# A change to a kernel

A Trainium2 kernel in Tile for eight cores. Each change is traced through the code before it is run; then its result is given, and at the end why.

## The inputs

From the reference program:

~~~python
kernel_name = 'mk_adaln_d1_jaxref_r4_1923bd'
~~~

The reference program's inputs, by name, type and shape, before any split over the cores:

~~~text
L0_attn_x: bfloat16 [2, 2048, 256]
L0_attn_Wq: bfloat16 [2, 128, 256]
L0_attn_Wk: bfloat16 [128, 256]
L0_attn_Wv: bfloat16 [128, 256]
L0_attn_Wo: bfloat16 [256, 256]
L0_ffn_Wg: bfloat16 [256, 8]
L0_ffn_bg: bfloat16 [8]
L0_ffn_Wt: bfloat16 [256, 1]
L0_ffn_bt: bfloat16 [1]
L0_ffn_W1: bfloat16 [8, 256, 1024]
L0_ffn_b1: bfloat16 [8, 1024]
L0_ffn_W2: bfloat16 [8, 1024, 256]
L0_ffn_b2: bfloat16 [8, 256]
L0_c: bfloat16 [2, 256]
L0_wmod: bfloat16 [256, 1536]
~~~

## The kernel

This version passes the check below.

~~~python
from contextlib import ExitStack
import numpy as np
import ml_dtypes
import concourse.bass as bass
from concourse import mybir
BF = mybir.dt.bfloat16
F32 = mybir.dt.float32
ACT = mybir.ActivationFunctionType
OP = mybir.AluOpType
AX = mybir.AxisListType
PSUM = bass.MemoryType.PSUM
NOSYNC = mybir.DependencyInfo(mybir.DependencyClass.NoSync, mybir.DependencyReason.DATA)
SYNC = mybir.DependencyInfo(mybir.DependencyClass.Sync, mybir.DependencyReason.DATA)
def input_shard_spec():
    return {"L0_attn_x": ("core_a", None, None), "L0_c": ("core_a", None)}
def _tables():
    hs = 128
    i = np.arange(hs // 2)
    theta = 10000.0 ** (-4.0 * i.astype(np.float32) / hs)
    tab = np.zeros((4, 128, 3, 512), np.float32)
    p = np.arange(128)
    for j in range(4):
        t = (512 * np.arange(4)[:, None] + 4 * p[None, :] + j).reshape(-1)
        ang = t[None, :].astype(np.float32) * theta[:, None].astype(np.float32)
        cos, sin = np.cos(ang), np.sin(ang)
        tab[j, 0::2, 0], tab[j, 1::2, 0] = cos, cos
        tab[j, 0::2, 1], tab[j, 1::2, 1] = -sin, sin
        for jp in range(4):
            tab[j, :, 2, jp * 128:(jp + 1) * 128] = (4 * p[:, None] + jp) <= (4 * p[None, :] + j)
    eye = np.eye(128, dtype=np.float32)
    swap = eye.reshape(128, 64, 2)[:, :, ::-1].reshape(128, 128)
    ident = np.concatenate([eye, swap], axis=1)
    bf = ml_dtypes.bfloat16
    return tab.reshape(4, 128, 1536).astype(bf), ident.astype(bf)
def kernel(tc, ins, outs):
    nc = tc.nc
    out = outs[0]
    x = ins["L0_attn_x"]
    tab_np, ident_np = _tables()
    tab_d = nc.inline_tensor(tab_np, name="ropemask")
    ident_d = nc.inline_tensor(ident_np, name="identswap")
    j = nc.sync.partition_id() % 4
    es = ExitStack()
    with es:
        cst = es.enter_context(tc.sbuf_pool(name="cst", bufs=1))
        sm = es.enter_context(tc.sbuf_pool(name="sm", bufs=2))
        ps = es.enter_context(tc.tile_pool(name="ps", bufs=1, space=PSUM))
        def big(name):
            return ps.tile([128, 4, 256], F32, name=name, tag="S", bufs=2)
        def mid(shape, dt, name):
            return ps.tile(shape, dt, name=name, tag="O", bufs=2)
        def misc(shape, dt, name):
            return ps.tile(shape, dt, name=name, tag="misc", bufs=2)
        es.enter_context(tc.manual_schedule())
        b4 = (nc.vector.partition_id() // 4) * 4
        nc.scalar.preload_act_table_set("natural_log_exp_and_others")
        cT = cst.tile([128, 2], BF, name="cT")
        ident = cst.tile([128, 256], BF, name="ident")
        wmod = cst.tile([128, 2, 1536], BF, name="wmod")
        wmv = ins["L0_wmod"].rearrange("(t p) n -> p t n", p=128)
        wq = cst.tile([128, 4, 256], BF, name="wq")
        xt = cst.tile([128, 4, 256], BF, name="xt")
        tab = cst.tile([128, 3, 512], BF, name="tab")
        wo = cst.tile([128, 2, 256], BF, name="wo")
        wgt = cst.tile([128, 2, 9], BF, name="wgt")
        bgt = cst.tile([1, 9], BF, name="bgt")
        b1r = cst.tile([64, 128], BF, name="b1r")
        b2t = cst.tile([8, 256], BF, name="b2t")
        xv = x[0].rearrange("(s p k) d -> p s k d", s=4, p=128, k=4)
        nc.scalar.dma_start(out=ident[:], in_=ident_d[:, :])
        nc.scalar.dma_start(out=wq[:, 2, :], in_=ins["L0_attn_Wk"][:, :])
        nc.scalar.dma_start(out=wq[:, 3, :], in_=ins["L0_attn_Wv"][:, :])
        for a in range(2):
            nc.sync.dma_start(out=xt[:, 2 * a:2 * a + 2, :],
                              in_=xv[:, 2 * a:2 * a + 2, bass.ds(j, 1), :].rearrange("p s k d -> p s (k d)"))
        nc.sync.dma_start(out=wmod[:, :, 0:512], in_=wmv[:, :, 0:512])
        nc.sync.dma_start(out=tab[:], in_=tab_d[bass.ds(j, 1), :, :].rearrange("o p n -> p (o n)"))
        nc.sync.dma_start(out=wmod[:, :, 512:1536], in_=wmv[:, :, 512:1536])
        nc.gpsimd.dma_start(out=cT[:], in_=ins["L0_c"].rearrange("o (t p) -> p (o t)", p=128))
        nc.gpsimd.dma_start(out=wq[:, 0:2, :], in_=ins["L0_attn_Wq"].rearrange("h k d -> k h d"))
        epst = cst.tile([128, 1], F32, name="epst")
        nc.vector.memset(epst[:], 1e-5)
        nhalf = cst.tile([128, 1], F32, name="nhalf")
        nc.gpsimd.memset(nhalf[:], -0.5)
        ee = cst.tile([128, 18], F32, name="ee")
        nc.gpsimd.memset(ee[:], float(np.e))
        ones = cst.tile([128, 128], BF, name="ones")
        nc.gpsimd.memset(ones[:], 1.0)
        Vc = cst.tile([128, 4, 4, 130], BF, name="Vc")
        nc.gpsimd.memset(Vc[:, :, :, 128:129], 1.0)
        nc.gpsimd.dma_start(out=wgt[:, :, 0:8], in_=ins["L0_ffn_Wg"].rearrange("(t p) n -> p t n", p=128))
        nc.gpsimd.dma_start(out=wgt[:, :, 8:9], in_=ins["L0_ffn_Wt"].rearrange("(t p) n -> p t n", p=128))
        nc.gpsimd.dma_start(out=bgt[:, 0:8], in_=ins["L0_ffn_bg"].rearrange("(o e) -> o e", o=1))
        nc.gpsimd.dma_start(out=bgt[:, 8:9], in_=ins["L0_ffn_bt"].rearrange("(o e) -> o e", o=1))
        nc.gpsimd.dma_start(out=wo[:], in_=ins["L0_attn_Wo"].rearrange("(t p) n -> p t n", p=128))
        nc.gpsimd.dma_start(out=b1r[:], in_=ins["L0_ffn_b1"].rearrange("e (f p) -> (e f) p", p=128))
        nc.gpsimd.dma_start(out=b2t[:], in_=ins["L0_ffn_b2"][:, :])
        W1 = [cst.tile([128, 2, 1024], BF, name=f"w1_{e}") for e in range(8)]
        W2 = [cst.tile([128, 8, 256], BF, name=f"w2_{e}") for e in range(8)]
        def load_w1(e):
            return nc.sync.dma_start(out=W1[e][:], in_=ins["L0_ffn_W1"][e].rearrange("(t p) f -> p t f", p=128))
        def load_w2(e):
            return nc.sync.dma_start(out=W2[e][:], in_=ins["L0_ffn_W2"][e].rearrange("(t p) d -> p t d", p=128))
        idn = ident[:, 0:128]
        swp = ident[:, 128:256]
        Kc = cst.tile([128, 4, 4, 128], BF, name="Kc")
        qT = cst.tile([128, 4, 2, 128], BF, name="qT")
        kv = [cst.tile([128, 256], BF, name=f"kv{s}") for s in range(4)]
        evr = [cst.tile([128, 8, 256], BF, name=f"evr{s}") for s in range(4)]
        fin = [cst.tile([128, 8, 256], BF, name=f"fin{s}") for s in range(4)]
        res = [cst.tile([128, 256], BF, name=f"res{s}") for s in range(4)]
        x1 = cst.tile([128, 4, 256], F32, name="x1")
        h2T = [cst.tile([128, 2, 256], BF, name=f"h2T{a}") for a in range(2)]
        acc = cst.tile([128, 4, 256], F32, name="acc")
        cc = es.enter_context(tc.collective(
            replica_groups=[list(range(8))],
            shared_outs=[t[:] for t in evr] + [t[:] for t in fin], sems=8))
        ce = sm.tile([128, 2], F32, name="ce")
        nc.scalar.activation(ce[:], cT[:], ACT.Exp, scale=-1.0)
        nc.vector.tensor_scalar_add(ce[:], ce[:], 1.0)
        nc.vector.reciprocal(ce[:], ce[:])
        sc = cst.tile([128, 2], BF, name="sc")
        nc.vector.tensor_mul(sc[:], cT[:], ce[:])
        wT = cst.tile([128, 2, 7, 128], BF, name="wT")
        def transpose_w(ws, lo, dt):
            pw = ps.tile([128, 4, 128], BF, name="pw", tag="S", bufs=2)
            for i, w in enumerate(ws):
                nc.tensor.transpose(pw[:, i, :], wq[:, w if w < 4 else w - 4, dt * 128:(dt + 1) * 128], idn if w < 4 else swp)
            nc.scalar.copy(out=wT[:, dt, lo:lo + len(ws), :], in_=pw[:, 0:len(ws), :])
        for dt in range(2):
            transpose_w((2, 6, 3), 0, dt)
        modc = cst.tile([128, 12], F32, name="modc")
        def mod_cols(cols):
            pm = misc([128, 8], F32, "pm")
            for i, col in enumerate(cols):
                for t in range(2):
                    nc.tensor.matmul(pm[:, i:i + 1], lhsT=wmod[:, t, col:col + 128], rhs=sc[:, t:t + 1],
                                     start=(t == 0), stop=(t == 1))
            return pm
        mv = cst.tile([128, 4, 2], F32, name="mv")
        lv = cst.tile([128, 4], F32, name="lv")
        rstd = cst.tile([128, 4], F32, name="rstd")
        xn = cst.tile([128, 4, 256], BF, name="xn")
        hT = [cst.tile([128, 2, 256], BF, name=f"hT{a}") for a in range(2)]
        def rope_mm(wi, wsi, a, tag="S"):
            pk = ps.tile([128, 2, 256], F32, name="pk", tag=tag, bufs=2)
            for v, w in enumerate((wi, wsi)):
                for dt in range(2):
                    nc.tensor.matmul(pk[:, v, :], lhsT=wT[:, dt, w, :], rhs=hT[a][:, dt, :], start=(dt == 0), stop=(dt == 1))
            return pk
        def rope_mul(pk, a):
            ra = sm.tile([128, 256], BF, name="ra")
            rb = sm.tile([128, 256], BF, name="rb")
            nc.vector.tensor_mul(ra[:], pk[:, 0, :], tab[:, 0, a * 256:(a + 1) * 256])
            nc.vector.tensor_mul(rb[:], pk[:, 1, :], tab[:, 1, a * 256:(a + 1) * 256])
            return ra, rb
        sts = [None] * 4
        def ln_stats(s):
            sts[s] = sm.tile([128, 6], F32, name="st", bufs=4)
            nc.vector.bn_stats(out=sts[s][:], in_=xt[:, s, :])
        def ln_rstd(a):
            for s in (2 * a, 2 * a + 1):
                nc.vector.bn_aggr(out=mv[:, s, :], in_=sts[s][:])
            sl = slice(2 * a, 2 * a + 2)
            nc.scalar.activation(lv[:, sl], mv[:, sl, 1], ACT.Ln, bias=epst[:])
            nc.scalar.activation(rstd[:, sl], lv[:, sl], ACT.Exp, scale=-0.5)
        def ln_apply(a):
            for s in (2 * a, 2 * a + 1):
                nc.vector.tensor_scalar(out=xn[:, s, :], in0=xt[:, s, :], scalar1=mv[:, s, 0:1],
                                        scalar2=rstd[:, s:s + 1], op0=OP.subtract, op1=OP.mult)
        def h_transpose(a):
            pt = mid([128, 2, 256], BF, "pt")
            for i in range(2):
                for dt in range(2):
                    nc.tensor.transpose(pt[:, dt, i * 128:(i + 1) * 128], xn[:, 2 * a + i, dt * 128:(dt + 1) * 128], idn)
            return pt
        def h_evac(a, pt):
            nc.scalar.activation(hT[a][:, 0, :], pt[:, 0, :], ACT.Identity, bias=modc[:, 0:1], scale=modc[:, 2:3])
            nc.vector.tensor_scalar(out=hT[a][:, 1, :], in0=pt[:, 1, :], scalar1=modc[:, 3:4], scalar2=modc[:, 1:2],
                                    op0=OP.mult, op1=OP.add)
        def v_mm(a):
            pv = misc([128, 2, 128], F32, "pv")
            for i in range(2):
                for dt in range(2):
                    nc.tensor.matmul(pv[:, i, :], lhsT=hT[a][:, dt, i * 128:(i + 1) * 128], rhs=wT[:, dt, 2, :],
                                     start=(dt == 0), stop=(dt == 1))
            return pv
        triggers = []
        def send_kv(a, pk, pv):
            for i in range(2):
                nc.scalar.copy(out=kv[2 * a + i][:, 128:256], in_=pv[:, i, :])
            ra, rb = rope_mul(pk, a)
            for i in range(2):
                s = 2 * a + i
                nc.vector.tensor_add(kv[s][:, 0:128], ra[:, i * 128:(i + 1) * 128], rb[:, i * 128:(i + 1) * 128])
                inc = cc.remote_dma_broadcast_einops(evr[s][:], kv[s][:], remote_sem=cc.sems[s], repeat="R p f -> S p R f")
                triggers.append(cc.last_trigger)
                cc.wait_inc(cc.sems[s], inc, acquire=[evr[s][:]])
        def q_rope(a, h, pq):
            ra, rb = rope_mul(pq, a)
            nc.vector.tensor_add(qT[:, 2 * a:2 * a + 2, h, :], ra[:].rearrange("p (s t) -> p s t", s=2),
                                 rb[:].rearrange("p (s t) -> p s t", s=2))
        gt = cst.tile([128, 4], F32, name="gt")
        gu = cst.tile([128, 4], F32, name="gu")
        gc = cst.tile([128, 4], F32, name="gc")
        wog = cst.tile([128, 2, 256], BF, name="wog")
        dg = cst.tile([128, 2, 128], BF, name="dg")
        woT = cst.tile([128, 2, 256], BF, name="woT")
        gbb = cst.tile([128, 256], BF, name="gbb")
        b1T = cst.tile([128, 64], F32, name="b1T")
        b2g = cst.tile([8, 256], BF, name="b2g")
        ln_stats(0)
        ln_stats(1)
        ln_rstd(0)
        for dt in range(2):
            transpose_w((0, 1, 4, 5), 3, dt)
        ln_apply(0)
        pm = mod_cols((0, 128, 256, 384))
        pt = h_transpose(0)
        ln_stats(2)
        nc.vector.tensor_copy(modc[:, 0:2], pm[:, 0:2])
        nc.vector.tensor_scalar_add(modc[:, 2:4], pm[:, 2:4], 1.0)
        h_evac(0, pt)
        ln_stats(3)
        ln_rstd(1)
        pk = rope_mm(0, 1, 0)
        pv = v_mm(0)
        send_kv(0, pk, pv)
        pq = rope_mm(3, 5, 0)
        pm = mod_cols((768, 896, 1024, 1152, 512, 640, 1280, 1408))
        pb1 = misc([128, 64], BF, "pb1")
        nc.tensor.transpose(pb1[:], b1r[:], ident[0:64, 0:64])
        ln_apply(1)
        pt = h_transpose(1)
        q_rope(0, 0, pq)
        h_evac(1, pt)
        pk = rope_mm(0, 1, 1)
        nc.scalar.copy(out=b1T[:], in_=pb1[:])
        nc.vector.tensor_copy(gc[:], pm[:, 4:8])
        nc.vector.tensor_copy(modc[:, 4:6], pm[:, 0:2])
        nc.vector.tensor_scalar_min(gu[:], gc[:], -0.25)
        nc.vector.tensor_scalar_add(modc[:, 6:8], pm[:, 2:4], 1.0)
        nc.vector.scalar_tensor_tensor(out=gt[:], in0=gc[:], scalar=0.25, in1=gu[:], op0=OP.max, op1=OP.subtract)
        nc.vector.scalar_tensor_tensor(out=gt[:], in0=gc[:], scalar=0.0, in1=gt[:], op0=OP.is_ge, op1=OP.mult)
        nc.vector.tensor_add(gc[:], gt[:], gu[:])
        for t in range(2):
            nc.scalar.mul(wog[:, t, :], wo[:, t, :], gc[:, t:t + 1])
        pv = v_mm(1)
        send_kv(1, pk, pv)
        for t in range(2):
            nc.scalar.mul(dg[:, t, :], idn, gc[:, 2 + t:3 + t])
        pq = rope_mm(4, 6, 0)
        q_rope(0, 1, pq)
        pq = [rope_mm(3, 5, 1, "O"), rope_mm(4, 6, 1, "O")]
        po = misc([128, 2, 256], BF, "po")
        for h in range(2):
            for t in range(2):
                nc.tensor.transpose(po[:, h, t * 128:(t + 1) * 128], wog[:, t, h * 128:(h + 1) * 128], idn)
        nc.scalar.copy(out=woT[:], in_=po[:])
        pg = misc([128, 256], F32, "pg")
        for t in range(2):
            nc.tensor.matmul(pg[:, t * 128:(t + 1) * 128], lhsT=ones[:], rhs=dg[:, t, :], start=True, stop=True)
        nc.scalar.copy(out=gbb[:], in_=pg[:])
        for e in range(8):
            for d in (load_w1(e), load_w2(e)):
                tc.add_manual_dep(d.ins, triggers[-1].ins.name, SYNC, reason="weights behind kv exchange")
        def copy_kv(s):
            src = evr[s][:, bass.ds(b4, 4), :]
            nc.vector.tensor_copy(Kc[:, s], src[:, :, 0:128])
            nc.vector.tensor_copy(Vc[:, s, :, 0:128], src[:, :, 128:256])
        mk = tab[:, 2, :].rearrange("p (a t) -> p a t", a=4)
        def scores(s, g):
            pS = big("pS")
            for jp in range(4):
                nc.tensor.matmul(pS[:, jp, :], lhsT=Kc[:, g, jp, :], rhs=qT[:, s].rearrange("p h t -> p (h t)"),
                                 start=True, stop=True)
            P = sm.tile([128, 4, 2, 128], BF, name="P", bufs=4)
            nc.scalar.activation(P[:].rearrange("p a h t -> p a (h t)"), pS[:], ACT.Exp, scale=float(128 ** -0.5))
            return P
        def mask(s, g, P):
            if g == s:
                for h in range(2):
                    nc.vector.tensor_mul(P[:, :, h, :], P[:, :, h, :], mk)
        def values(s, g, pO, P):
            for h in range(2):
                for jp in range(4):
                    nc.tensor.matmul(pO[:, h, 0:129], lhsT=P[:, jp, h, :], rhs=Vc[:, g, jp, 0:129],
                                     start=(g == 0 and jp == 0 and h == 0), stop=(g == s and jp == 3),
                                     skip_group_check=True)
        def post(s, pO):
            On = sm.tile([128, 2, 128], BF, name="On")
            rl = sm.tile([128, 2], F32, name="rl")
            nc.vector.reciprocal(rl[:], pO[:, :, 128])
            nc.vector.tensor_mul(On[:], pO[:, :, 0:128], rl[:].unsqueeze(2).to_broadcast([128, 2, 128]))
            yield
            pOT = misc([128, 256], BF, "pOT")
            for h in range(2):
                nc.tensor.transpose(pOT[:, h * 128:(h + 1) * 128], On[:, h, :], idn)
            OT = sm.tile([128, 256], BF, name="OT")
            nc.vector.tensor_copy(OT[:], pOT[:])
            yield
            py = misc([128, 256], F32, "py")
            for h in range(2):
                nc.tensor.matmul(py[:], lhsT=OT[:, h * 128:(h + 1) * 128], rhs=woT[:, h, :], start=(h == 0), stop=(h == 1))
            nc.vector.tensor_add(x1[:, s, :], py[:], xt[:, s, :])
            st = sm.tile([128, 6], F32, name="st", bufs=4)
            m2 = sm.tile([128, 2], F32, name="m2")
            rs2 = sm.tile([128, 1], F32, name="rs2")
            nc.vector.bn_stats(out=st[:], in_=x1[:, s, :])
            nc.vector.bn_aggr(out=m2[:], in_=st[:])
            nc.gpsimd.tensor_scalar_add(rs2[:], m2[:, 1:2], 1e-5)
            nc.gpsimd.tensor_tensor(rs2[:], rs2[:], nhalf[:, 0:1], op=OP.pow)
            yield
            yield
            xn2 = sm.tile([128, 256], BF, name="xn2")
            nc.vector.tensor_scalar(out=xn2[:], in0=x1[:, s, :], scalar1=m2[:, 0:1], scalar2=rs2[:],
                                    op0=OP.subtract, op1=OP.mult)
            yield
            ph = misc([128, 256], BF, "ph")
            for t in range(2):
                nc.tensor.transpose(ph[:, t * 128:(t + 1) * 128], xn2[:, t * 128:(t + 1) * 128], idn)
            hs = slice((s % 2) * 128, (s % 2 + 1) * 128)
            nc.scalar.activation(h2T[s // 2][:, 0, hs], ph[:, 0:128], ACT.Identity, bias=modc[:, 4:5], scale=modc[:, 6:7])
            nc.vector.tensor_scalar(out=h2T[s // 2][:, 1, hs], in0=ph[:, 128:256], scalar1=modc[:, 7:8], scalar2=modc[:, 5:6],
                                    op0=OP.mult, op1=OP.add)
            if s % 2:
                yield
                yield from router(s // 2)
        ww = cst.tile([128, 4, 8], F32, name="ww")
        def router(a):
            pl = misc([128, 2, 16], F32, "pl")
            for i in range(2):
                for t in range(2):
                    nc.tensor.matmul(pl[:, i, 0:9], lhsT=h2T[a][:, t, i * 128:(i + 1) * 128], rhs=wgt[:, t, :],
                                     start=(t == 0), stop=False)
                nc.tensor.matmul(pl[:, i, 0:9], lhsT=ones[0:1, :], rhs=bgt[:], start=False, stop=True)
            lg = sm.tile([128, 2, 9], F32, name="lg")
            mx = sm.tile([128, 2], F32, name="mx")
            nc.vector.tensor_reduce(out=mx[:], in_=pl[:, :, 0:8], axis=AX.X, op=OP.max)
            nc.vector.tensor_tensor(lg[:, :, 0:8], pl[:, :, 0:8], mx[:].unsqueeze(2).to_broadcast([128, 2, 8]), op=OP.subtract)
            nc.vector.tensor_scalar_mul(lg[:, :, 8:9], pl[:, :, 8:9], -1.0)
            ex = sm.tile([128, 2, 9], F32, name="ex")
            if a == 0:
                nc.scalar.activation(ex[:], lg[:], ACT.Exp)
            else:
                nc.gpsimd.tensor_tensor(ex[:], ee[:].rearrange("p (a b) -> p a b", a=2), lg[:], op=OP.pow)
                yield
                yield
            yield
            w = ww[:, 2 * a:2 * a + 2, :]
            ssum = sm.tile([128, 2, 2], F32, name="ssum")
            nc.vector.tensor_reduce(out=ssum[:, 0, :], in_=ex[:, :, 0:8], axis=AX.X, op=OP.add)
            nc.vector.tensor_scalar(out=ssum[:, 1, :], in0=ex[:, :, 8], scalar1=8.0, scalar2=8.0, op0=OP.mult, op1=OP.add)
            nc.vector.reciprocal(ssum[:], ssum[:])
            nc.vector.tensor_mul(w, ex[:, :, 0:8], ssum[:, 0, :].unsqueeze(2).to_broadcast([128, 2, 8]))
            nc.vector.tensor_sub(w, w, ssum[:, 1, :].unsqueeze(2).to_broadcast([128, 2, 8]))
            nc.vector.tensor_scalar_max(w, w, 0.0)
            wsum = sm.tile([128, 2], F32, name="wsum")
            wz = sm.tile([128, 2], F32, name="wz")
            nc.vector.tensor_reduce(out=wsum[:], in_=w, axis=AX.X, op=OP.add)
            nc.vector.tensor_single_scalar(wz[:], wsum[:], 0.0, op=OP.is_equal)
            nc.vector.tensor_add(wsum[:], wsum[:], wz[:])
            nc.vector.reciprocal(wsum[:], wsum[:])
            nc.vector.tensor_mul(w, w, wsum[:].unsqueeze(2).to_broadcast([128, 2, 8]))
            wwb = sm.tile([128, 2, 8], BF, name="wwb")
            nc.vector.tensor_copy(wwb[:], w)
            yield
            wwT = sm.tile([8, 256], BF, name="wwT")
            pwt = misc([8, 256], BF, "pwt")
            for i in range(2):
                nc.tensor.transpose(pwt[:, i * 128:(i + 1) * 128], wwb[:, i, :], idn)
            nc.vector.tensor_copy(wwT[:], pwt[:])
            yield
            for i in range(2):
                s = 2 * a + i
                pb = misc([128, 256], F32, "pb")
                nc.tensor.matmul(pb[:], lhsT=wwT[:, i * 128:(i + 1) * 128], rhs=b2g[:], start=True, stop=True)
                nc.vector.tensor_add(acc[:, s, :], pb[:], x1[:, s, :])
        active = []
        def step():
            for g in list(active):
                try:
                    next(g)
                except StopIteration:
                    active.remove(g)
        H1 = {}
        def layer1(a, e, between=lambda: None):
            h1 = sm.tile([128, 8, 256], BF, name="h1", bufs=3)
            H1[a, e] = h1
            for q in range(2):
                p1 = big("p1")
                for f4 in range(4):
                    f = q * 4 + f4
                    for t in range(2):
                        nc.tensor.matmul(p1[:, f4, :], lhsT=W1[e][:, t, f * 128:(f + 1) * 128], rhs=h2T[a][:, t, :],
                                         start=(t == 0), stop=(t == 1))
                for f4 in range(4):
                    f = q * 4 + f4
                    nc.scalar.activation(h1[:, f, :], p1[:, f4, :], ACT.Gelu_apprx_tanh,
                                         bias=b1T[:, e * 8 + f:e * 8 + f + 1])
                between()
        def layer2(a, e):
            for i in range(2):
                s = 2 * a + i
                p2 = mid([128, 256], F32, "p2")
                for f in range(8):
                    nc.tensor.matmul(p2[:], lhsT=H1[a, e][:, f, i * 128:(i + 1) * 128], rhs=W2[e][:, f, :],
                                     start=(f == 0), stop=(f == 7))
                dst = acc[:, s, :] if e < 7 else res[s][:]
                nc.vector.scalar_tensor_tensor(out=dst, in0=p2[:], scalar=ww[:, s, e:e + 1], in1=acc[:, s, :],
                                               op0=OP.mult, op1=OP.add)
                if e == 7:
                    inc = cc.remote_dma_broadcast_einops(fin[s][:], res[s][:], remote_sem=cc.sems[4 + s],
                                                         repeat="R p f -> S p R f")
                    cc.wait_inc(cc.sems[4 + s], inc, acquire=[fin[s][:]])
                    nc.sync.dma_start(
                        out=out[:, s * 512:(s + 1) * 512, :].rearrange("b (p k) d -> p b (k d)", k=4),
                        in_=fin[s][:].rearrange("p (b k) d -> p b (k d)", b=2))
        def scale_w2(e):
            nc.vector.tensor_mul(W2[e][:], W2[e][:], gbb[:].unsqueeze(1).to_broadcast([128, 8, 256]))
        units = [(s, g) for s in range(4) for g in range(s + 1)]
        copy_kv(0)
        pOs = {}
        Pt = {0: scores(*units[0])}
        copy_kv(1)
        Pt[1] = scores(*units[1])
        for h in range(2):
            q_rope(1, h, pq[h])
        for u, (s, g) in enumerate(units):
            if u in (1, 2):
                copy_kv(u + 1)
            mask(s, g, Pt[u])
            if u + 2 < len(units):
                Pt[u + 2] = scores(*units[u + 2])
            step()
            if g == 0:
                pOs[s] = mid([128, 2, 256], F32, "pO")
            values(s, g, pOs[s], Pt.pop(u))
            if g == s:
                active.append(post(s, pOs[s]))
                next(active[-1])
            if u == 3:
                nc.vector.tensor_mul(b2g[:], b2t[:], gbb[0:8, :])
        seq = [(a, e) for a in range(2) for e in range(8)]
        layer1(*seq[0], between=step)
        scale_w2(0)
        for n in range(1, 16):
            layer1(*seq[n], between=step)
            layer2(*seq[n - 1])
            if seq[n][0] == 0:
                scale_w2(seq[n][1])
        layer2(*seq[15])
~~~

## The check

Each version is built for the chip and then run in the instruction-level simulator with its race detector on. The run must end, and the outputs must be finite and agree with the reference within bounds. A version can fail by a data race, a semaphore race, a deadlock, NaN or inf, wrong values, a read of memory that it has not written, or a refusal by the build. The simulator fills memory that was never written with NaN and refuses most reads of bytes that still belong to an earlier tile. Tile gives a tile its slot at its first write; tiles of one tag take their slots in the order in which the code first writes them, while other ready work may be reordered; a deadlock over slots is found when the kernel is built.

## Change 1, to the kernel above

~~~diff
--- before.py
+++ after.py
@@ -293,6 +293,7 @@
             nc.vector.reciprocal(rl[:], pO[:, :, 128])
             nc.vector.tensor_mul(On[:], pO[:, :, 0:128], rl[:].unsqueeze(2).to_broadcast([128, 2, 128]))
             yield
+            yield
             pOT = misc([128, 256], BF, "pOT")
             for h in range(2):
                 nc.tensor.transpose(pOT[:, h * 128:(h + 1) * 128], On[:, h, :], idn)
@@ -323,9 +324,6 @@
             nc.scalar.activation(h2T[s // 2][:, 0, hs], ph[:, 0:128], ACT.Identity, bias=modc[:, 4:5], scale=modc[:, 6:7])
             nc.vector.tensor_scalar(out=h2T[s // 2][:, 1, hs], in0=ph[:, 128:256], scalar1=modc[:, 7:8], scalar2=modc[:, 5:6],
                                     op0=OP.mult, op1=OP.add)
-            if s % 2:
-                yield
-                yield from router(s // 2)
         ww = cst.tile([128, 4, 8], F32, name="ww")
         def router(a):
             pl = misc([128, 2, 16], F32, "pl")
@@ -340,13 +338,9 @@
             nc.vector.tensor_tensor(lg[:, :, 0:8], pl[:, :, 0:8], mx[:].unsqueeze(2).to_broadcast([128, 2, 8]), op=OP.subtract)
             nc.vector.tensor_scalar_mul(lg[:, :, 8:9], pl[:, :, 8:9], -1.0)
             ex = sm.tile([128, 2, 9], F32, name="ex")
-            if a == 0:
-                nc.scalar.activation(ex[:], lg[:], ACT.Exp)
-            else:
-                nc.gpsimd.tensor_tensor(ex[:], ee[:].rearrange("p (a b) -> p a b", a=2), lg[:], op=OP.pow)
+            nc.gpsimd.tensor_tensor(ex[:], ee[:].rearrange("p (a b) -> p a b", a=2), lg[:], op=OP.pow)
+            for _ in range(3):
                 yield
-                yield
-            yield
             w = ww[:, 2 * a:2 * a + 2, :]
             ssum = sm.tile([128, 2, 2], F32, name="ssum")
             nc.vector.tensor_reduce(out=ssum[:, 0, :], in_=ex[:, :, 0:8], axis=AX.X, op=OP.add)
@@ -365,11 +359,13 @@
             wwb = sm.tile([128, 2, 8], BF, name="wwb")
             nc.vector.tensor_copy(wwb[:], w)
             yield
+            yield
             wwT = sm.tile([8, 256], BF, name="wwT")
             pwt = misc([8, 256], BF, "pwt")
             for i in range(2):
                 nc.tensor.transpose(pwt[:, i * 128:(i + 1) * 128], wwb[:, i, :], idn)
             nc.vector.tensor_copy(wwT[:], pwt[:])
+            yield
             yield
             for i in range(2):
                 s = 2 * a + i
@@ -384,21 +380,24 @@
                 except StopIteration:
                     active.remove(g)
         H1 = {}
-        def layer1(a, e, between=lambda: None):
-            h1 = sm.tile([128, 8, 256], BF, name="h1", bufs=3)
-            H1[a, e] = h1
+        def layer1_chunk(a, e, q):
+            if q == 0:
+                H1[a, e] = sm.tile([128, 8, 256], BF, name="h1", bufs=3)
+            h1 = H1[a, e]
+            p1 = big("p1")
+            for f4 in range(4):
+                f = q * 4 + f4
+                for t in range(2):
+                    nc.tensor.matmul(p1[:, f4, :], lhsT=W1[e][:, t, f * 128:(f + 1) * 128], rhs=h2T[a][:, t, :],
+                                     start=(t == 0), stop=(t == 1))
+            for f4 in range(4):
+                f = q * 4 + f4
+                nc.scalar.activation(h1[:, f, :], p1[:, f4, :], ACT.Gelu_apprx_tanh,
+                                     bias=b1T[:, e * 8 + f:e * 8 + f + 1])
+            step()
+        def layer1(a, e):
             for q in range(2):
-                p1 = big("p1")
-                for f4 in range(4):
-                    f = q * 4 + f4
-                    for t in range(2):
-                        nc.tensor.matmul(p1[:, f4, :], lhsT=W1[e][:, t, f * 128:(f + 1) * 128], rhs=h2T[a][:, t, :],
-                                         start=(t == 0), stop=(t == 1))
-                for f4 in range(4):
-                    f = q * 4 + f4
-                    nc.scalar.activation(h1[:, f, :], p1[:, f4, :], ACT.Gelu_apprx_tanh,
-                                         bias=b1T[:, e * 8 + f:e * 8 + f + 1])
-                between()
+                layer1_chunk(a, e, q)
         def layer2(a, e):
             for i in range(2):
                 s = 2 * a + i
@@ -433,6 +432,8 @@
             if u + 2 < len(units):
                 Pt[u + 2] = scores(*units[u + 2])
             step()
+            if u == 9:
+                layer1_chunk(0, 0, 0)
             if g == 0:
                 pOs[s] = mid([128, 2, 256], F32, "pO")
             values(s, g, pOs[s], Pt.pop(u))
@@ -442,10 +443,13 @@
             if u == 3:
                 nc.vector.tensor_mul(b2g[:], b2t[:], gbb[0:8, :])
         seq = [(a, e) for a in range(2) for e in range(8)]
-        layer1(*seq[0], between=step)
+        layer1_chunk(0, 0, 1)
+        active.append(router(0))
         scale_w2(0)
         for n in range(1, 16):
-            layer1(*seq[n], between=step)
+            layer1(*seq[n])
+            if n == 3:
+                active.append(router(1))
             layer2(*seq[n - 1])
             if seq[n][0] == 0:
                 scale_w2(seq[n][1])
~~~

### Trace

1. The diff in order.
- `post` gains a `yield` between `On` and `pOT` (tag `misc`).
- `post` loses `yield from router(s // 2)`, which ran for odd `s`.
- `router`: `ex` is always made by the gpsimd `pow`, from `ee` and `lg`, followed by three yields.
- `router`: one more yield after `wwb`, and one more after the `wwT` copy.
- `layer1` is split into `layer1_chunk(a, e, q)` (tag `S` for `p1`, tag `h1` made at `q == 0`), which always ends in `step()`.
- The unit loop issues `layer1_chunk(0, 0, 0)` at `u == 9`.
- The tail issues chunk `(0, 0, 1)`, then appends `router(0)`. `router(1)` is appended at `n == 3`, before `layer2(*seq[n - 1])`.

2. The new yield in `post`, and h2T for the early chunk. The units are (0,0), (1,0), (1,1), (2,0), (2,1), (2,2), (3,0), (3,1), (3,2), (3,3), numbered u = 0 to 9.
`post(0)` starts at u=0. u=1 does nothing, u=2 does `pOT`, u=3 does `py` and the statistics, u=4 nothing, u=5 `xn2`, and u=6 writes `h2T[0]` columns 0:128.
`post(1)` starts at u=2. u=3 does nothing, u=4 `pOT`, u=5 `py`, u=6 nothing, u=7 `xn2`, and u=8 writes `h2T[0]` columns 128:256.
Does chunk (0,0,0) read `h2T[0]` too soon? It comes after the `step()` of u=9, and both halves were written in the code by u=8. That place closes.

3. The other operands of that chunk. `W1[0]` is filled by `load_w1(0)`, and `b1T` by `nc.scalar.copy(out=b1T[:], in_=pb1[:])`; both are written earlier in the code. `p1` takes a slot of tag `S` after the scores of unit 9, which were issued at u=7 by `Pt[u + 2] = scores(*units[u + 2])`. The `S` tile before it has its reader, the Exp of `scores`, already written, so the slot can come free. `h1` is entered in `H1[0, 0]` at q=0 and found again at q=1. No fault here.

4. The gpsimd `pow` for a=0. `ee` is an SBUF F32 tile of 18 columns holding e, viewed as [128, 2, 9]; `lg` and `ex` are SBUF F32 [128, 2, 9]. No PSUM operand reaches GpSimd, which the Trainium skill's PSUM page says cannot access PSUM. `lg` comes from VectorE instructions that read `pl`. The operand memories are legal, and the a=1 branch already had this form.

5. `post(2)` and `post(3)`. `post(2)` starts at u=5: u=6 nothing, u=7 `pOT`, u=8 `py`, u=9 nothing. The step inside chunk (0,0,0) does `xn2`, and the step inside chunk (0,0,1) writes `h2T[1]` columns 0:128.
`post(3)` becomes active at the end of u=9. The step in chunk (0,0,1) does nothing for it; n=1 q=0 does `pOT`, q=1 `py`; n=2 q=0 nothing, q=1 `xn2`; n=3 q=0 writes the rest of `h2T[1]`.
`router(1)`, appended at n=3, first runs at n=4, so its `h2T[1]` is complete. Its eight resumptions end with n=7, and `layer2(1, 0)` comes at n=9. The second half is in order.

6. `router(0)` needs the same count. It is appended after chunk (0,0,1), so that chunk's step does not touch it. The resumptions are:
- n=1 q=0: `pl`, `mx`, `lg`, `ex`, stopping at the first of three yields.
- n=1 q=1: second yield.
- n=2 q=0: third yield.
- n=2 q=1: `ssum`, `w = ww[:, 0:2, :]` written, `wwb`.
- n=3 q=0: the extra yield.
- n=3 q=1: `wwT`.
- n=4 q=0: the extra yield.
- n=4 q=1: `nc.vector.tensor_add(acc[:, s, :], pb[:], x1[:, s, :])` for s = 0, 1.

7. Who reads those bytes, and when? At n=1, after both chunks of `layer1(0, 1)`, the loop issues `layer2(*seq[0])`, which is `layer2(0, 0)`:
`nc.vector.scalar_tensor_tensor(out=dst, in0=p2[:], scalar=ww[:, s, e:e + 1], in1=acc[:, s, :], ...)` with s = 0, 1 and e = 0.
At this point `router(0)` has had two resumptions. `ww[:, 0:2, :]` is first written at the fourth, one turn of `n` later, and `acc[:, 0:2, :]` at the eighth, three turns later.
Could another line have filled either one? `ww` is created by `cst.tile` and written only through `w` in `router`. `acc` is written only by `router` and by `layer2`. No memset touches either.

8. Could the scheduler move the router's writes ahead of the read? Dependencies are taken from the order in which the code issues accesses. A write of `ww` issued after the read is a write-after-read, so it is held behind the read instead of feeding it. The read in `layer2(0, 0)` therefore has no producer on any schedule.

9. Compared with the version before: there `post(1)` ran on into the router at u=8, wrote `ww` at u=9, made `wwT` in the first chunk of `layer1(0, 0)` and wrote `acc` in the second. `layer2(0, 0)` at n=1 came after all of that. The removed `yield from` carried this order, and nothing in the new loop delays `layer2` to match.

10. A second effect, if execution went on: `layer2(0, 0)`, `(0, 1)` and `(0, 2)` at n=1, 2, 3 add into `acc`, and the router's `tensor_add` at n=4 q=1 then overwrites `acc` with `pb + x1`. The first three experts' contributions to slices 0 and 1 would be lost. This comes after the unwritten read.

11. Other orders after the finding. `b2g` is scaled at u=3, well before its reader at n=4. `scale_w2(0)` still precedes `layer2(0, 0)`. `h1` has three slots, and at most two of its tiles await `layer2`. The remote broadcasts and their semaphores are untouched.

12. Weighing. The first fault met is the VectorE instruction of `layer2(0, 0)`, which reads `ww[:, 0, 0:1]` and `acc[:, 0, :]` while neither has been written. It is certain on every schedule. NaN values and lost sums would only follow from it. The forecast is a refusal for reading memory that was never written.

Verdict before the run: it reads memory that it has not written, or goes out of bounds (chance of passing: 2 in 100).

### Result

The version read memory that it had not written, or went out of bounds.

~~~text
concourse.bass_interp.WorkerFailure: Worker process crashed during simulation: 1 (exit code 1), 2 (exit code 1), 3 (exit code 1), 4 (exit code 1), 5 (exit code 1), 6 (exit code 1), 7 (exit code 1), 8 (exit code 1)
Worker 1 raised RuntimeError: Attempt to read data for sbuf tensor acc_185 (id: 59) accessed memory that's uninitialized
(The other workers' errors are in this exception's `raised`, and on stderr.)
~~~

## Trying a fix

Step 7 found it: `acc_185` is the tile `acc`, unwritten when `layer2(0, 0)` reads it at n=1. `router(0)` writes it at its eighth resumption, n=4 q=1. A repair must hold layer 2 until then, with five `h1` slots, keeping the router's spread.

~~~diff
--- before.py
+++ after.py
@@ -383,5 +383,5 @@
         def layer1_chunk(a, e, q):
             if q == 0:
-                H1[a, e] = sm.tile([128, 8, 256], BF, name="h1", bufs=3)
+                H1[a, e] = sm.tile([128, 8, 256], BF, name="h1", bufs=5)
             h1 = H1[a, e]
             p1 = big("p1")
@@ -451,6 +451,8 @@
             if n == 3:
                 active.append(router(1))
-            layer2(*seq[n - 1])
+            if n >= 4:
+                layer2(*seq[n - 4])
             if seq[n][0] == 0:
                 scale_w2(seq[n][1])
-        layer2(*seq[15])
+        for n in range(12, 16):
+            layer2(*seq[n])
~~~

`layer2(0, 0)` now follows both chunks of n=4, so `ww` and `acc` are written and no expert's sum is overwritten. `layer2(1, 0)` comes at n=12, after `router(1)` ends at n=7. Five `h1` tiles are live at most, matching five slots; the sixth reuses the slot released at n=4. The two added slots take 8192 bytes per partition, on a recount near 180,000 of about 212,992. Space and a hidden later fault are the remaining risks. Chance of passing: 90 in 100.

The patched version passed the check.

The run confirms that the patched version passes; it was not run on a chip. The patch cures the fault: `layer2(0, 0)` follows the router's eighth resumption. "A repair must hold layer 2 until then" is too strong: resuming the router sooner could also serve. It gives up the close pairing of layers, moves the first two `fin` broadcasts from n=8 to n=11, leaves four layer-2 calls after the loop, and spends 8192 bytes.

## Why change 1 failed

The rule that decides the case comes from the check, which refuses a read of unwritten memory. A generator's write exists only from the resumption that issues it, and a later write in code order cannot feed an earlier read. Before the change, the `yield from` in `post` and a shorter router put both writes ahead of the first layer-2 call.

By the code, the outputs on a chip would be harmed too (not run). `layer2(0, 0)` would use stale `ww` and `acc` bytes, but the late `tensor_add` replaces that result. The harm that reaches the output is the loss of three experts' sums in slices 0 and 1.

The trace in hindsight. The forecast of the trace was right, and steps 6 and 7 decided it. The message confirms `acc`; it leaves unproved that the same instruction's `ww` operand was unwritten, which the code shows, and it does not say why `acc` is the operand reported. Step 10's lost sums were never reached by the run. Step 12 is wrong that the lost sums would follow from the unwritten read: they come from the late `tensor_add`, and would be lost even if `ww` and `acc` had held earlier values. The patched version does not have that second fault: its `tensor_add` for a=0 is issued in the second chunk's `step()` at n=4, before the first `layer2`.

To carry over. When a change moves a generator's start or adds yields to it, count its resumptions up to each write and compare them with the turn in which the main loop first reads those bytes.
